# A change to a kernel

A Trainium2 kernel in Tile for eight cores. Each change is traced through the code before it is run; then its result is given, and at the end why.

## The inputs

From the reference program:

~~~python
kernel_name = 'mk_xattn_ffn_d1_seqx_r8_5ba744'
~~~

The reference program's inputs, by name, type and shape, before any split over the cores:

~~~text
x: bfloat16 [16, 256, 128]
ctx_768: bfloat16 [16, 1601, 96]
L0_xattn_Wq: bfloat16 [128, 1024]
L0_xattn_Wk: bfloat16 [96, 1024]
L0_xattn_Wv: bfloat16 [96, 1024]
L0_xattn_Wo: bfloat16 [1024, 128]
L0_xattn_bo: bfloat16 [128]
L0_ffn_router_weight: bfloat16 [32, 128]
L0_ffn_router_bias: bfloat16 [32]
L0_ffn_gate_w: bfloat16 [32, 64, 128]
L0_ffn_up_w: bfloat16 [32, 64, 128]
L0_ffn_down_w: bfloat16 [32, 128, 64]
L0_ffn_shared_gate_w: bfloat16 [128, 128]
L0_ffn_shared_up_w: bfloat16 [128, 128]
L0_ffn_shared_down_w: bfloat16 [128, 128]
~~~

## The kernel

This version passes the check below.

~~~python
from contextlib import ExitStack
from concourse import bass, mybir
from concourse.bass import MemoryType
from concourse.kernels.custom_comms.mesh import tile_mesh_allgather_device
F32 = mybir.dt.float32
F16 = mybir.dt.float16
BF16 = mybir.dt.bfloat16
ALU = mybir.AluOpType
ACTF = mybir.ActivationFunctionType
ENG = mybir.EngineType
PSUM = MemoryType.PSUM
NK = 1601
NT = 13
TAIL = NK - 12 * 128
SHIFT = 64.0
NV = 13
def input_shard_spec():
    s = ("core_a", "core_b", "hbm")
    return {"x": (s, None, None), "ctx_768": (s, None, None)}
class Background:
    def __init__(self):
        self.reset()
    def reset(self):
        self.step = 0
        self.queue = []
        self.pe = self.dve = self.act = 0
        self.credit = 140
        self.forced = False
        self.done = 0
    def add(self, name, gen, due):
        at = next((k for k, i in enumerate(self.queue) if i[3] > due), len(self.queue))
        self.queue.insert(at, [name, gen, self.step, due])
    def run_one(self, item):
        try:
            pe, dve, wait = next(item[1])
            item[2] = self.step + wait
            self.pe -= pe
            self.dve -= dve
        except StopIteration:
            self.queue.remove(item)
    def fill(self, pe, dve):
        self.pe = min(self.pe + pe, pe)
        self.dve = min(self.dve + dve, dve)
        self.act = min(self.act + self.credit, self.credit)
        while self.pe > 0 and self.dve > 0:
            item = next((i for i in self.queue if i[2] <= self.step), None)
            if item is None:
                return
            self.run_one(item)
    def finish(self, name=None):
        while True:
            last = next((i for i in self.queue if i[0] == name), None)
            if not self.queue or (name and last is None):
                return
            self.forced = True
            self.run_one(next(i for i in self.queue if i is last or not name or not i[0].startswith("post")))
            self.forced = False
def kernel(tc, ins, outs):
    nc = tc.nc
    out = outs[0]
    x_d, ctx_d = ins["x"], ins["ctx_768"]
    with ExitStack() as es:
        cp = es.enter_context(tc.tile_pool(name="const", bufs=1))
        wp = es.enter_context(tc.tile_pool(name="work", bufs=3))
        kp = es.enter_context(tc.tile_pool(name="kt", bufs=NV))
        pp = es.enter_context(tc.tile_pool(name="pt", bufs=4))
        dp = es.enter_context(tc.tile_pool(name="dr", bufs=1, space=MemoryType.DRAM))
        ps_s = es.enter_context(tc.tile_pool(name="ps_s", bufs=3, space=PSUM))
        ps_a = es.enter_context(tc.tile_pool(name="ps_a", bufs=2, space=PSUM))
        ps_m = es.enter_context(tc.tile_pool(name="ps_m", bufs=3, space=PSUM))
        es.enter_context(tc.manual_schedule(engines={ENG.PE, ENG.Activation, ENG.DVE, ENG.Pool}))
        vcopy, acopy = nc.vector.tensor_copy, nc.scalar.copy
        def mm_tile(shape, dt=F32):
            return ps_m.tile(shape, dt, tag="mm", name="mm")
        x_sb = cp.tile([128, 4, 128], BF16, name="x_sb")
        ctx_sb = cp.tile([128, 2, NT, 96], BF16, name="ctx_sb")
        wqT = cp.tile([128, 8, 128], BF16, name="wqT")
        wkT = cp.tile([128, 8, 96], BF16, name="wkT")
        wv_sb = cp.tile([96, 1024], BF16, name="wv_sb")
        wo_sb = cp.tile([128, 8, 128], BF16, name="wo_sb")
        bo_sb = cp.tile([128, 128], BF16, name="bo_sb")
        rb_sb = cp.tile([128, 32], BF16, name="rb_sb")
        rwT_sb = cp.tile([128, 1, 32], BF16, name="rwT_sb")
        gT = cp.tile([128, 17, 128], BF16, name="gT")
        uT = cp.tile([128, 17, 128], BF16, name="uT")
        dT = cp.tile([128, 17, 128], BF16, name="dT")
        d_sb = cp.tile([128, 17, 128], BF16, name="d_sb")
        ld = nc.sync.dma_start
        xv = [x_d[0, :, :].rearrange("(p j) h -> p j h", p=128), x_d[1, :, :].rearrange("(j p) h -> p j h", p=128)]
        cv = [ctx_d[b, 0:1536, :].rearrange("(p j) c -> p j c", p=128) for b in range(2)]
        ldt = nc.sync.dma_start_transpose
        ld(out=x_sb[:, 0:2, :], in_=xv[0])
        ld(out=ctx_sb[:, 0, 0:4, :], in_=cv[0][:, 0:4, :])
        ldt(out=wkT[:, 0:4, :], in_=ins["L0_xattn_Wk"][:, 0:512])
        ldt(out=wqT[:, 0:4, :], in_=ins["L0_xattn_Wq"][:, 0:512])
        ld(out=wv_sb[:], in_=ins["L0_xattn_Wv"][:, :])
        ld(out=ctx_sb[:, 0, 4:12, :], in_=cv[0][:, 4:12, :])
        ld(out=ctx_sb[0:TAIL, 0, 12, :], in_=ctx_d[0, 1536:NK, :])
        ldt(out=wkT[:, 4:8, :], in_=ins["L0_xattn_Wk"][:, 512:1024])
        ldt(out=wqT[:, 4:8, :], in_=ins["L0_xattn_Wq"][:, 512:1024])
        ld(out=x_sb[:, 2:4, :], in_=xv[1])
        ld(out=ctx_sb[:, 1, 0:12, :], in_=cv[1])
        ld(out=ctx_sb[0:TAIL, 1, 12, :], in_=ctx_d[1, 1536:NK, :])
        ldt(out=rwT_sb[:], in_=ins["L0_ffn_router_weight"][:, :])
        ld(out=bo_sb[:], in_=ins["L0_xattn_bo"][:].partition_broadcast(128))
        ld(out=rb_sb[:], in_=ins["L0_ffn_router_bias"][:].partition_broadcast(128))
        ld(out=wo_sb[:], in_=ins["L0_xattn_Wo"][:, :].rearrange("(c p) d -> p c d", p=128))
        ld(out=d_sb[:, 0:16, :].rearrange("p c (k i) -> p (c k) i", k=2),
           in_=ins["L0_ffn_down_w"][:, :, :].rearrange("e h i -> h e i"))
        ld(out=d_sb[:, 16, :], in_=ins["L0_ffn_shared_down_w"][:, :])
        for w, (routed, shared) in ((gT, ("gate_w", "shared_gate_w")), (uT, ("up_w", "shared_up_w"))):
            ldt(out=w[:, 0:16, :].rearrange("h c i -> h (c i)").unsqueeze(1),
                in_=ins["L0_ffn_" + routed][:, :, :].rearrange("e i h -> (e i) h"))
            ldt(out=w[:, 16:17, :], in_=ins["L0_ffn_" + shared][:, :])
        ldt(out=dT[:], in_=d_sb[:].rearrange("h c i -> h (c i)"))
        idb = cp.tile([128, 128], BF16, name="idb")
        idh = cp.tile([128, 128], F16, name="idh")
        idf = cp.tile([128, 128], F32, name="idf")
        warm = cp.tile([128, 512], BF16, name="warm")
        nc.vector.memset(warm[:], 0.0)
        nc.gpsimd.memset(idf[:], 0.0)
        nc.gpsimd.affine_select(out=idf[:], in_=idf[:], compare_op=ALU.not_equal, fill=1.0, base=0,
                                pattern=[[-1, 128]], channel_multiplier=1)
        nhalf = cp.tile([128, 4], F32, name="nhalf")
        nc.gpsimd.memset(nhalf[:], -0.5)
        vcopy(out=idb[:], in_=idf[:])
        vcopy(out=idh[:], in_=idf[:])
        def pe_warm(n, cols=512):
            w = ps_a.tile([128, 512], F32, name="acc", tag="acc")
            for _ in range(n):
                nc.tensor.matmul(w[:, 0:cols], warm[:, 0:128], warm[:, 0:cols], start=True, stop=True)
        pe_warm(6)
        def ln_stats(src, mv, t):
            st = wp.tile([128, 6], F32, name="st", tag="st")
            nc.vector.bn_stats(out=st[:], in_=src)
            nc.vector.bn_aggr(out=mv[:, t, :], in_=st[:])
        def ln_rstd(mv, rs, t0, t1):
            nc.vector.tensor_scalar(out=rs[:, t0:t1], in0=mv[:, t0:t1, 1], scalar1=1e-5, scalar2=None, op0=ALU.add)
            nc.gpsimd.tensor_tensor(out=rs[:, t0:t1], in0=rs[:, t0:t1], in1=nhalf[:, t0:t1], op=ALU.pow)
        def ln_apply(dst, src, mv, rs, t):
            nc.vector.tensor_scalar(out=dst, in0=src, scalar1=mv[:, t, 0:1], scalar2=rs[:, t:t + 1],
                                    op0=ALU.subtract, op1=ALU.mult)
        xn = cp.tile([128, 4, 128], F16, name="xn")
        xnT = cp.tile([128, 512], F16, name="xnT")
        mva = cp.tile([128, 4, 2], F32, name="mva")
        rsa = cp.tile([128, 4], F32, name="rsa")
        def ln1_stats(b):
            for t in (2 * b, 2 * b + 1):
                ln_stats(x_sb[:, t, :], mva, t)
            ln_rstd(mva, rsa, 2 * b, 2 * b + 2)
        def ln1_apply(b):
            for t in (2 * b, 2 * b + 1):
                ln_apply(xn[:, t, :], x_sb[:, t, :], mva, rsa, t)
        def ln1_tr(b, eng):
            pt = mm_tile([128, 256], F16)
            for i in range(2):
                nc.tensor.transpose(pt[:, i * 128:(i + 1) * 128], xn[:, 2 * b + i, :], idh[:])
            eng(out=xnT[:, b * 256:(b + 1) * 256], in_=pt[:])
        ctxT = cp.tile([97, 2, NK], BF16, name="ctxT")
        QP = cp.tile([97, 2, 16, 256], F16, name="QP")
        nc.gpsimd.memset(ctxT[96:97, 0, :], SHIFT)
        nc.gpsimd.memset(QP[96:97, 0, 0:2, :], 0.0)
        def ctx_transpose(b, j0, j1, eng):
            pt = mm_tile([96, 1024], BF16)
            for j in range(j0, j1):
                n = 128 if j < 12 else TAIL
                nc.tensor.transpose(pt[:, (j - j0) * 128:(j - j0) * 128 + n], ctx_sb[0:n, b, j, :],
                                    idb[0:n, 0:n])
            n = min(NK, j1 * 128) - j0 * 128
            eng(out=ctxT[0:96, b, j0 * 128:j0 * 128 + n], in_=pt[:, 0:n])
        Am = cp.tile([128, 16, 96], F16, name="Am")
        def a_mm(p0, p1, e1, e2):
            n = p1 - p0
            ms = [mm_tile([128, 4, 96]) for _ in range(2)]
            for p in range(p0, p1):
                for sd in range(2):
                    o = sd * 64
                    nc.tensor.matmul(ms[sd][:, p - p0, :], wqT[o:o + 64, p, :], wkT[o:o + 64, p, :],
                                     start=True, stop=True)
            av = Am[:].rearrange("c (p s) d -> c p s d", s=2)
            for sd, e in enumerate((e1, e2)):
                e(out=av[:, p0:p1, sd, :], in_=ms[sd][:, 0:n, :])
        def q_proj(b, p):
            if (b, p) == (0, 0):
                for i, eng in enumerate((acopy, vcopy)):
                    m = mm_tile([96, 256])
                    nc.tensor.matmul(m[:], Am[:, i, :], xnT[:, 0:256], start=True, stop=True)
                    eng(out=QP[0:96, b, i, :], in_=m[:])
            else:
                m = mm_tile([96, 2, 256])
                for i in range(2):
                    nc.tensor.matmul(m[:, i, :], Am[:, 2 * p + i, :], xnT[:, b * 256:(b + 1) * 256], start=True, stop=True)
                vcopy(out=QP[0:96, b, 2 * p:2 * p + 2, :], in_=m[:])
        VT = {}
        def v_alloc(b, p):
            VT[b, p] = kp.tile([128, NT, 2, 65], F16, name="vt", tag="vt")
            nc.gpsimd.memset(VT[b, p][:, :, :, 64:65], 1.0)
        def v_proj(b, p, c, eng=None):
            v = VT[b, p]
            j0, j1 = 4 * c, min(4 * c + 4, NT)
            n = 128 if c < 3 else TAIL
            m = mm_tile([128, 4, 2, 64])
            for j in range(j0, j1):
                nc.tensor.matmul(m[0:n, j - j0, :, :], ctxT[0:96, b, j * 128:j * 128 + n],
                                 wv_sb[:, p * 128:(p + 1) * 128], start=True, stop=True)
            (eng or vcopy)(out=v[0:n, j0:j1, :, 0:64], in_=m[0:n, 0:j1 - j0, :, :])
        ln1_stats(0)
        ctx_transpose(0, 0, 4, acopy)
        pe_warm(2)
        a_mm(0, 1, acopy, acopy)
        ln1_apply(0)
        ln1_tr(0, vcopy)
        v_alloc(0, 0)
        q_proj(0, 0)
        v_proj(0, 0, 0, acopy)
        pe_warm(2)
        sel = cp.tile([32, 2048], F16, name="sel")
        tiny = cp.tile([128, 32], F32, name="tiny")
        gs_t = [cp.tile([128, 8], F32, name="gs%d" % t) for t in range(4)]
        def late_consts():
            nc.gpsimd.memset(sel[:], 1.0)
            nc.gpsimd.affine_select(out=sel[:], in_=sel[:], compare_op=ALU.is_ge, fill=0.0, base=0,
                                    pattern=[[1, 2048]], channel_multiplier=-64)
            nc.gpsimd.affine_select(out=sel[:], in_=sel[:], compare_op=ALU.is_ge, fill=0.0, base=63,
                                    pattern=[[-1, 2048]], channel_multiplier=64)
            nc.gpsimd.memset(onesf[:], 1.0)
            nc.gpsimd.iota(tiny[:], pattern=[[-1, 32]], base=0, channel_multiplier=0,
                           allow_small_or_imprecise_dtypes=True)
            nc.gpsimd.tensor_scalar(out=tiny[:], in0=tiny[:], scalar1=1e-20, scalar2=0.0, op0=ALU.mult, op1=ALU.add)
            for t in range(4):
                nc.gpsimd.memset(gs_t[t][:], -3e38)
        rwT = cp.tile([128, 32], F32, name="rwT")
        xb = cp.tile([128, 4, 128], F32, name="xb")
        rbf = cp.tile([128, 32], F32, name="rbf")
        def small_prep():
            nc.gpsimd.tensor_scalar(out=rwT[:], in0=rwT_sb[:, 0, :], scalar1=0.5, scalar2=0.0, op0=ALU.mult, op1=ALU.add)
            for t in range(4):
                nc.gpsimd.tensor_tensor(out=xb[:, t, :], in0=x_sb[:, t, :], in1=bo_sb[:], op=ALU.add)
            nc.gpsimd.tensor_scalar(out=rbf[:], in0=rb_sb[:], scalar1=2.0, scalar2=1.0, op0=ALU.mult, op1=ALU.add)
        nc.gpsimd.memset(QP[96:97, 0, 2:16, :], 0.0)
        nc.gpsimd.memset(ctxT[96:97, 1, :], SHIFT)
        nc.gpsimd.memset(QP[96:97, 1, :, :], 0.0)
        bg = Background()
        def g_q(b, p):
            q_proj(b, p)
            yield 262, 598, 0
        def g_v(b, p):
            while bg.done < 8 * b + p - NV + 1:
                yield 0, 0, 1
            v_alloc(b, p)
            for c in range(4):
                v_proj(b, p, c)
                yield (264, 598, 0) if c < 3 else (66, 200, 0)
        def g_start():
            ctx_transpose(0, 4, 8, vcopy)
            yield 264, 600, 0
            v_proj(0, 0, 1)
            yield 264, 598, 0
            ctx_transpose(0, 8, 13, vcopy)
            yield 330, 700, 0
            v_proj(0, 0, 2)
            yield 264, 598, 0
            v_proj(0, 0, 3)
            yield 66, 200, 0
        def g_a(p0, p1):
            a_mm(p0, p1, vcopy, vcopy)
            yield 100 * (p1 - p0), 800, 0
        def g_b1():
            ln1_stats(1)
            yield 0, 700, 3
            ln1_apply(1)
            yield 0, 400, 1
            ln1_tr(1, vcopy)
            yield 131, 330, 0
            for j0, j1 in ((0, 4), (4, 8), (8, 12), (12, 13)):
                ctx_transpose(1, j0, j1, vcopy)
                yield 264, 598, 0
        def g_w():
            late_consts()
            small_prep()
            yield 0, 0, 8
            m = mm_tile([128, 32])
            nc.tensor.matmul(m[:], onesf[:], rwT[:], start=True, stop=True)
            nc.vector.scalar_tensor_tensor(out=rwT[:], in0=m[:], scalar=-1.0 / 128, in1=rwT[:], op0=ALU.mult, op1=ALU.add)
            yield 66, 100, 0
        OT = [cp.tile([128, 8, 128], F16, name="oT%d" % t) for t in range(4)]
        RL = cp.tile([128, 64], F32, name="RL")
        fin_a = cp.tile([128, 386], BF16, name="fin_a")
        fin_b = cp.tile([64, 256], BF16, name="fin_b")
        rl_used = [0]
        class Unit:
            def __init__(self, b, tiles, p):
                self.b, self.tiles, self.p = b, tiles, p
                self.nq = len(tiles)
                self.w = 128 * self.nq
                self.per = 2 // self.nq
                self.q0 = (tiles[0] % 2) * 128
                self.steps = [list(range(j, min(j + self.per, 12))) for j in range(0, 12, self.per)] + [[12]]
                self.acc = None
                self.sims, self.pts = {}, {}
            def rows(self, i):
                return 128 if self.steps[i][0] < 12 else TAIL
            def sim(self, i):
                if i == 0:
                    bg.finish("q%d_%d" % (self.b, self.p))
                s = ps_s.tile([128, self.per, 2, self.w], F32, name="s", tag="s")
                n = self.rows(i)
                for k, j in enumerate(self.steps[i]):
                    nc.tensor.matmul(s[0:n, k, :, :], ctxT[:, self.b, j * 128:j * 128 + n],
                                     QP[:, self.b, 2 * self.p:2 * self.p + 2, self.q0:self.q0 + self.w],
                                     start=True, stop=True)
                self.sims[i] = s
            def exp(self, i):
                n, nj = self.rows(i), len(self.steps[i])
                pt = pp.tile([128, self.per, 2, self.w], BF16, name="pt", tag="pt")
                nc.scalar.activation(out=pt[0:n, 0:nj, :, :], in_=self.sims.pop(i)[0:n, 0:nj, :, :], func=ACTF.Exp,
                                     scale=0.125)
                self.pts[i] = pt
            def av(self, i):
                if self.acc is None:
                    bg.finish("v%d_%d" % (self.b, self.p))
                    self.acc = ps_a.tile([128, 4, 128], F32, name="acc", tag="acc")
                n, pt = self.rows(i), self.pts.pop(i)
                for k, j in enumerate(self.steps[i]):
                    for h in range(2):
                        for t in range(self.nq):
                            nc.tensor.matmul(self.acc[:, h * self.nq + t, 0:65], pt[0:n, k, h, t * 128:t * 128 + 128],
                                             VT[self.b, self.p][0:n, j, h, :],
                                             start=(j == 0 and h == 0 and t == 0), stop=(j == 12),
                                             skip_group_check=True)
                if i == len(self.steps) - 1:
                    self.norm()
            def norm(self):
                bg.done += 1
                nq, ns = self.nq, 2 * self.nq
                rl = RL[:, rl_used[0]:rl_used[0] + ns]
                rl_used[0] += ns
                nc.vector.reciprocal(out=rl, in_=self.acc[:, 0:ns, 64])
                on = wp.tile([128, 2, 2, 64], F16, name="on", tag="on")
                nc.vector.tensor_tensor(
                    out=on[:, 0:nq, :, :].rearrange("q t h d -> q h t d"),
                    in0=self.acc[:, 0:ns, 0:64].rearrange("q (h t) d -> q h t d", t=nq),
                    in1=rl.rearrange("q (h t) -> q h t", t=nq).unsqueeze(3).to_broadcast([128, 2, nq, 64]),
                    op=ALU.mult)
                def g():
                    yield 0, 100, 3
                    tp = mm_tile([128, nq, 128], F16)
                    for i in range(nq):
                        nc.tensor.transpose(tp[:, i, :], on[:, i, :, :], idh[:])
                    for i, t in enumerate(self.tiles):
                        vcopy(out=OT[t][:, self.p, :], in_=tp[:, i, :])
                    yield 66 * nq, 200 * nq, 0
                bg.add("fin%d_%d" % (self.tiles[0], self.p), g(), -1)
        posts = {}
        def post_bufs(nt, key):
            n = nt * 128
            if key in posts:
                posts[key]["routed"] = 0
                return posts[key]
            posts[key] = dict(
                key=key, nt=nt, n=n, routed=0,
                x1=cp.tile([128, nt, 128], F32, name="x1" + key),
                xn2=cp.tile([128, nt, 128], F32, name="xn2" + key),
                xnTf=cp.tile([128, n], F32, name="xnTf" + key),
                xnTh=cp.tile([128, n], F16, name="xnTh" + key),
                wT=cp.tile([32, n], F16, name="wT" + key),
                hid=cp.tile([128, 17, n], F16, name="hid" + key),
                mv=cp.tile([128, 2, 2], F32, name="mv" + key),
                rs=cp.tile([128, 2], F32, name="rs" + key))
            if key != "t":
                posts[key]["wd"] = dp.tile([32, n], F16, name="wd" + key)
                posts[key]["wb"] = cp.tile([128, 16, n], F16, name="wb" + key)
            return posts[key]
        def wo_mm(y, t, c):
            nc.tensor.matmul(y, OT[t][:, c, :], wo_sb[:, c, :], start=(c == 0), stop=(c == 7))
        def x1_stats(B, i, t, y):
            nc.vector.tensor_tensor(out=B["x1"][:, i, :], in0=y, in1=xb[:, t, :], op=ALU.add)
            ln_stats(B["x1"][:, i, :], B["mv"], i)
        def x1_transpose(B):
            tp = mm_tile([128, 512])
            for i in range(B["nt"]):
                nc.tensor.transpose(tp[:, i * 128:(i + 1) * 128], B["xn2"][:, i, :], idf[:])
            return tp[:, 0:B["n"]]
        def g_wo(B, tiles):
            for i, t in enumerate(tiles):
                y = mm_tile([128, 128])
                for c in range(4):
                    wo_mm(y[:], t, c)
                yield 264, 0, 0
                for c in range(4, 8):
                    wo_mm(y[:], t, c)
                x1_stats(B, i, t, y[:])
                yield 264, 500, 0
            nt = len(tiles)
            ln_rstd(B["mv"], B["rs"], 0, nt)
            yield 0, 100, 3
            for i in range(nt):
                ln_apply(B["xn2"][:, i, :], B["x1"][:, i, :], B["mv"], B["rs"], i)
            yield 0, 200 * nt, 4
            tp = x1_transpose(B)
            vcopy(out=B["xnTh"][:], in_=tp)
            vcopy(out=B["xnTf"][:], in_=tp)
            yield 132 * nt, 400 * nt, 3
        def router_logits(B):
            lg = mm_tile([128, B["nt"], 32])
            for i in range(B["nt"]):
                nc.tensor.matmul(lg[:, i, :], B["xnTf"][:, i * 128:(i + 1) * 128], rwT[:], start=True, stop=True)
            return lg
        def router_tanh(B, lg, scale=1.0):
            th = wp.tile([128, B["nt"], 32], F32, name="rth", tag="rth")
            nc.scalar.activation(out=th[:], in_=lg[:], func=ACTF.Tanh, scale=scale)
            return th
        def router_pick(B, th, t, scale):
            nt = B["nt"]
            def tl(name, shape, dt=F32):
                return wp.tile([128] + shape, dt, name=name, tag=name)
            v = nc.vector
            sf = tl("sf", [nt, 32])
            v.tensor_tensor(out=sf[:], in0=th[:], in1=rbf[:].unsqueeze(1).to_broadcast([128, nt, 32]), op=ALU.add)
            yield
            m8 = tl("m8", [nt, 4, 8])
            for i in range(nt):
                for g in range(4):
                    v.max(out=m8[:, i, g, :], in_=sf[:, i, g * 8:(g + 1) * 8])
            yield
            g8 = tl("g8", [nt, 8])
            for i in range(nt):
                v.tensor_tensor(out=gs_t[t + i][:, 0:4], in0=m8[:, i, :, 0], in1=m8[:, i, :, 1], op=ALU.add)
            sc = tl("sc", [nt, 32])
            v.tensor_scalar(out=sc[:], in0=th[:], scalar1=1.0, scalar2=None, op0=ALU.add)
            yield
            for i in range(nt):
                v.max(out=g8[:, i, :], in_=gs_t[t + i][:])
            yield
            tm = tl("tm", [nt, 32])
            for i in range(nt):
                v.scalar_tensor_tensor(out=tm[:, i, :].rearrange("p (g e) -> p g e", g=4),
                                       in0=gs_t[t + i][:, 0:4].unsqueeze(2).to_broadcast([128, 4, 8]),
                                       scalar=g8[:, i, 1:2],
                                       in1=sf[:, i, :].rearrange("p (g e) -> p g e", g=4),
                                       op0=ALU.is_ge, op1=ALU.mult)
            yield
            v.tensor_tensor(out=tm[:], in0=tm[:], in1=tiny[:].unsqueeze(1).to_broadcast([128, nt, 32]), op=ALU.add)
            yield
            t8 = tl("t8", [nt, 8])
            for i in range(nt):
                v.max(out=t8[:, i, :], in_=tm[:, i, :])
            yield
            ws = tl("wsel", [nt, 32])
            sm = tl("sm", [nt])
            for i in range(nt):
                v.scalar_tensor_tensor(out=ws[:, i, :], in0=tm[:, i, :], scalar=t8[:, i, 3:4], in1=sc[:, i, :],
                                       op0=ALU.is_ge, op1=ALU.mult, accum_out=sm[:, i:i + 1])
            yield
            v.tensor_scalar(out=sm[:], in0=sm[:], scalar1=2e-20, scalar2=None, op0=ALU.add)
            yield
            v.reciprocal(out=sm[:], in_=sm[:])
            yield
            wh = tl("wh", [nt, 32], F16)
            for i in range(nt):
                v.tensor_scalar(out=wh[:, i, :], in0=ws[:, i, :], scalar1=sm[:, i:i + 1], scalar2=scale, op0=ALU.mult,
                                op1=ALU.mult)
            B["wh"] = wh
        def router_T(B, tp, eng):
            for i in range(B["nt"]):
                nc.tensor.transpose(tp[:, i * 128:(i + 1) * 128], B["wh"][:, i, :], idh[:])
            eng(out=B["wT"][:], in_=tp)
        def g_router(B, t):
            lg = router_logits(B)
            yield 100, 0, 1
            th = router_tanh(B, lg)
            yield 0, 0, 1
            for _ in router_pick(B, th, t, 1.25):
                yield 0, 150 * B["nt"], 1
            yield 0, 150, 3
            tp = mm_tile([32, 512], F16)
            router_T(B, tp[:, 0:B["n"]], vcopy)
            nc.sync.dma_start(out=B["wd"][:], in_=B["wT"][:])
            wv_ = B["wd"][:].rearrange("(c k) n -> k c n", k=2)
            for k in range(2):
                nc.sync.dma_start(out=B["wb"][k * 64:(k + 1) * 64, :, :], in_=wv_[k].partition_broadcast(64))
            B["routed"] = bg.step + 15
            yield 66 * B["nt"], 330, 0
        def chunk_gu(g, u, B, c):
            nc.tensor.matmul(g, gT[:, c, :], B["xnTh"][:], start=True, stop=True)
            nc.tensor.matmul(u, uT[:, c, :], B["xnTh"][:], start=True, stop=True)
        def g_chunk(B, cs):
            n, m = B["n"], len(cs)
            while bg.act < 0 and not bg.forced:
                yield 0, 0, 1
            bg.act -= 264
            gu = mm_tile([128, 2, m, n])
            for i, c in enumerate(cs):
                chunk_gu(gu[:, 0, i, :], gu[:, 1, i, :], B, c)
            yield n * m, 0, 2
            th = wp.tile([128, m, n], F32, name="th", tag="th")
            nc.scalar.activation(out=th[:], in_=gu[:, 0], func=ACTF.Tanh, scale=0.5)
            t1 = wp.tile([128, m, n], F32, name="t1", tag="t1")
            nc.vector.scalar_tensor_tensor(out=t1[:], in0=th[:], scalar=1.0, in1=gu[:, 0], op0=ALU.add, op1=ALU.mult)
            yield 0, m * n + 80, 0
            h = B["hid"][:, cs[0]:cs[0] + m, :]
            if cs == [16]:
                nc.vector.scalar_tensor_tensor(out=h, in0=t1[:], scalar=0.5, in1=gu[:, 1], op0=ALU.mult, op1=ALU.mult)
            else:
                nc.vector.tensor_tensor(out=h, in0=t1[:], in1=gu[:, 1], op=ALU.mult)
            yield 0, m * n + 80, 0
        def g_hid(B):
            while not B["routed"] or (B["routed"] > bg.step and not bg.forced):
                yield 0, 0, 1
            for c in range(0, 16, 4):
                nc.vector.tensor_tensor(out=B["hid"][:, c:c + 4, :], in0=B["hid"][:, c:c + 4, :],
                                        in1=B["wb"][:, c:c + 4, :], op=ALU.mult)
                yield 0, 2 * B["n"] + 66, 0
        def g_down(B, i, t):
            y = mm_tile([128, 128])
            for c in range(17):
                nc.tensor.matmul(y[:], B["hid"][:, c, i * 128:(i + 1) * 128], dT[:, c, :],
                                 start=(c == 0), stop=(c == 16))
                if c % 6 == 5:
                    yield 400, 0, 0
            nc.vector.tensor_tensor(out=fin_a[:, t * 128:(t + 1) * 128], in0=y[:], in1=B["x1"][:, i, :], op=ALU.add)
            yield 330, 200, 0
        def add_post(tiles, key, due):
            B = post_bufs(len(tiles), key)
            m = 256 // B["n"]
            todo = [[16]] + [list(range(c, c + m)) for c in range(0, 16, m)]
            busy = [0]
            def chunks(second):
                while todo:
                    while second and not bg.forced and any(i[0][0] == "v" for i in bg.queue):
                        yield 0, 0, 1
                    if todo:
                        busy[0] += 1
                        yield from g_chunk(B, todo.pop(0))
                        busy[0] -= 1
            def body():
                while busy[0] or todo:
                    yield 0, 0, 1
                yield from g_hid(B)
                for i, t in enumerate(tiles):
                    yield from g_down(B, i, t)
            def head():
                yield from g_wo(B, tiles)
                for second in (False, True):
                    bg.add("post" + key, chunks(second), due)
                bg.add("post" + key, body(), due)
                yield from g_router(B, tiles[0])
            bg.add("head" + key, head(), -1)
        onesf = cp.tile([128, 128], F32, name="onesf")
        def check_sums():
            cl = wp.tile([128, 64], F32, name="cl", tag="cl", bufs=1)
            bad = wp.tile([128, 1], F32, name="bad", tag="bad", bufs=1)
            nc.vector.tensor_scalar(out=cl[:], in0=RL[:], scalar1=1e-30, scalar2=1e20, op0=ALU.max, op1=ALU.min)
            nc.vector.scalar_tensor_tensor(out=cl[:], in0=cl[:], scalar=1.0, in1=RL[:], op0=ALU.mult,
                                           op1=ALU.not_equal, accum_out=bad[:])
            tot = ps_a.tile([128, 1], F32, name="acc", tag="acc")
            nc.tensor.matmul(tot[:], onesf[:], bad[:], start=True, stop=True)
            return tot
        def flag_sums(tot):
            nc.scalar.copy(out=fin_a[:, 384:386], in_=tot[:].to_broadcast([128, 2]))
        def tail_ffn(y, t):
            B = post_bufs(1, "t")
            x1 = B["x1"][:, 0, :]
            xh = wp.tile([128, 128], F16, name="xh", tag="xh", bufs=1)
            acopy(out=x1, in_=y)
            ln_stats(y, B["mv"], 0)
            ln_rstd(B["mv"], B["rs"], 0, 1)
            pe_warm(4, 256)
            tf = mm_tile([128, 128])
            nc.tensor.transpose(tf[:], x1, idf[:])
            acopy(out=B["xnTf"][:], in_=tf[:])
            pe_warm(3, 256)
            lg = router_logits(B)
            tot = check_sums()
            ln_apply(xh[:], x1, B["mv"], B["rs"], 0)
            th = router_tanh(B, lg, B["rs"][:, 0:1])
            flag_sums(tot)
            gather_a()
            pe_warm(5, 256)
            tp = mm_tile([128, 128], F16)
            nc.tensor.transpose(tp[:], xh[:], idh[:])
            vcopy(out=B["xnTh"][:], in_=tp[:])
            pick = router_pick(B, th, t, 2.5)
            G, W = {}, {}
            def gate(k):
                cs = [16] if k == 4 else list(range(4 * k, 4 * k + 4))
                m = len(cs)
                g = ps_s.tile([128, 4, 128], F32, name="s", tag="s")
                for i, c in enumerate(cs):
                    nc.tensor.matmul(g[:, i, :], gT[:, c, :], B["xnTh"][:], start=True, stop=True)
                sg = wp.tile([128, 4, 128], F16, name="sg", tag="sg", bufs=5)
                G[k] = [cs, sg, g[:, 1:2, :]]
                if k == 4:
                    up(k)
                nc.scalar.activation(out=sg[:, 0:m, :], in_=g[:, 0:m, :], func=ACTF.Silu)
            def up(k):
                if k != 4:
                    G[k][2] = ps_m.tile([128, 4, 128], F32, name="mm", tag="mm")[:]
                for i, c in enumerate(G[k][0]):
                    nc.tensor.matmul(G[k][2][:, i, :], uT[:, c, :], B["xnTh"][:], start=True, stop=True)
            def gu(k):
                gate(k)
                up(k)
            def ucopy(k):
                us = wp.tile([128, 4, 128], F16, name="us", tag="us", bufs=2)
                acopy(out=us[:], in_=G[k][2])
                G[k][2] = us[:]
            def t2(k):
                cs, sg, u = G[k]
                m = len(cs)
                nc.vector.tensor_tensor(out=B["hid"][:, cs[0]:cs[0] + m, :], in0=sg[:, 0:m, :], in1=u, op=ALU.mult)
            def wb(k):
                w = ps_s.tile([128, 4, 128], F32, name="s", tag="s")
                for i in range(4):
                    c = 4 * k + i
                    nc.tensor.matmul(w[:, i, :], sel[:, c * 128:(c + 1) * 128], B["wT"][:], start=True, stop=True)
                W[k] = wp.tile([128, 4, 128], F16, name="wbt", tag="wbt", bufs=4)
                acopy(out=W[k][:], in_=w[:])
            def hid(k, i0=0, i1=4):
                h = B["hid"][:, 4 * k + i0:4 * k + i1, :]
                nc.vector.tensor_tensor(out=h, in0=h, in1=W[k][:, i0:i1, :], op=ALU.mult)
            gate(4)
            gu(0)
            gu(1)
            ucopy(0)
            gu(2)
            ucopy(1)
            yd = ps_a.tile([64, 2, 128], F32, name="acc", tag="acc")
            for j in range(2):
                nc.tensor.matmul(yd[:, j, :], idf[:].rearrange("k (m j) -> k j m", j=2)[:, j, :], x1, start=(j == 0),
                                 stop=False, skip_group_check=True)
            gate(3)
            for _ in range(7):
                next(pick)
            t2(4)
            for _ in pick:
                pass
            tp = ps_a.tile([32, 512], F16, name="acc", tag="acc")
            router_T(B, tp[:, 0:128], vcopy)
            up(3)
            t2(0)
            def down(k):
                for c in G[k][0]:
                    h = B["hid"][:, c, :].rearrange("i (m j) -> i j m", j=2)
                    for j in range(2):
                        nc.tensor.matmul(yd[:, j, :], h[:, j, :], dT[:, c, :], start=False, stop=(c == 15),
                                         skip_group_check=True)
            wb(0)
            t2(1)
            wb(1)
            t2(2)
            hid(0)
            pe_warm(1)
            wb(2)
            down(4)
            wb(3)
            hid(1)
            t2(3)
            down(0)
            hid(2)
            hid(3, 0, 2)
            hid(3, 2, 4)
            down(1)
            down(2)
            down(3)
            acopy(out=fin_b[:], in_=yd[:].rearrange("m j h -> m (j h)"))
        every_a = cp.tile([128, 8, 386], BF16, name="every_a")
        every_b = cp.tile([64, 8, 256], BF16, name="every_b")
        ov = out[:, :, :].rearrange("(r b) (j p) h -> b j p r h", r=8, p=128, j=2)
        groups = [list(range(8))]
        def gather_a():
            tile_mesh_allgather_device(tc, every_a[:], fin_a[:], "R p f -> S p R f", replica_groups=groups)
            nc.sync.dma_start(out=out[:, :, :].rearrange("(r b) (p j) h -> b p r (j h)", r=8, p=128)[0],
                              in_=every_a[:, :, 0:256])
            nc.sync.dma_start(out=ov[1, 0], in_=every_a[:, :, 256:384])
        def gather_b():
            tile_mesh_allgather_device(tc, every_b[:], fin_b[:], "R p f -> S p R f", replica_groups=groups)
            nc.sync.dma_start(out=out[:, :, :].rearrange("(r b) (j m k) h -> b j m r (k h)", r=8, j=2, k=2)[1, 1],
                              in_=every_b[:])
        def true_max():
            zt = cp.tile([128, 97], F16, name="zt")
            nc.vector.memset(zt[:], 0.0)
            for b in range(2):
                for h in range(16):
                    for j in range(2):
                        mx = wp.tile([128, 4], F32, name="mx", tag="mx")
                        for c in range(4):
                            n = min(512, NK - 512 * c)
                            sc = ps_s.tile([128, 512], F32, name="s", tag="s")
                            nc.tensor.matmul(sc[:, 0:n], QP[0:96, b, h, j * 128:(j + 1) * 128],
                                             ctxT[0:96, b, c * 512:c * 512 + n], start=True, stop=True)
                            nc.vector.tensor_reduce(out=mx[:, c:c + 1], in_=sc[:, 0:n], op=ALU.max,
                                                    axis=mybir.AxisListType.X)
                        m1 = wp.tile([128, 1], F32, name="m1", tag="m1")
                        nc.vector.tensor_reduce(out=m1[:], in_=mx[:], op=ALU.max, axis=mybir.AxisListType.X)
                        nc.vector.tensor_scalar(out=zt[:, 96:97], in0=m1[:], scalar1=-1.0 / SHIFT, scalar2=None,
                                                op0=ALU.mult)
                        tp = mm_tile([97, 128], F16)
                        nc.tensor.transpose(tp[:], zt[:], idh[:])
                        vcopy(out=QP[96:97, b, h, j * 128:(j + 1) * 128], in_=tp[96:97, :])
        def run(guarded):
            units = [Unit(0, [0, 1], p) for p in range(8)] + [Unit(1, [2], p) for p in range(8)] + \
                    [Unit(1, [3], p) for p in range(8)]
            flat = [(u, i) for u in units for i in range(len(u.steps))]
            bg.reset()
            rl_used[0] = 0
            if guarded:
                true_max()
                bg.add("v0_0", g_v(0, 0), 1)
            else:
                bg.add("start", g_start(), 1)
                bg.add("a1", g_a(1, 4), 8)
                bg.add("a2", g_a(4, 8), 40)
                bg.add("b1", g_b1(), 70)
                bg.add("w", g_w(), 90)
                for p in range(8):
                    if p:
                        bg.add("q0_%d" % p, g_q(0, p), 13 * p - 3)
                    bg.add("q1_%d" % p, g_q(1, p), 102 + 7 * p - 3)
            for p in range(8):
                if p:
                    bg.add("v0_%d" % p, g_v(0, p), 13 * p - 3)
                bg.add("v1_%d" % p, g_v(1, p), 104 + 7 * p - 2)
            flat[0][0].sim(0)
            flat[1][0].sim(1)
            if not guarded:
                pe_warm(2)
            late = None
            for s, (u, i) in enumerate(flat):
                bg.step = s
                ui = units.index(u)
                if ui == 8 and i == 5:
                    bg.finish("fin0_7")
                    add_post([0, 1], "b0", 110)
                if ui == 16 and i == 5:
                    bg.finish("fin2_7")
                    add_post([2], "b1a", 170)
                u.exp(i)
                if s + 2 < len(flat):
                    flat[s + 2][0].sim(flat[s + 2][1])
                if late:
                    late[0].av(late[1])
                bg.fill(*((165, 440) if u.b == 0 else (300, 480 if ui < 12 else 650)))
                late = (u, i)
            bg.finish()
            v, k = late
            quick = wp.tile([128, 1], F32, name="quick", tag="quick", bufs=1)
            nc.scalar.activation(out=quick[:], in_=nhalf[:, 0:1], func=ACTF.Silu)
            v.av(k)
            yw = mm_tile([128, 128])
            nc.tensor.matmul(yw[:], idb[:], x_sb[:, 3, :], start=True, stop=False)
            nc.tensor.matmul(yw[:], idb[:], bo_sb[:], start=False, stop=False)
            for c in range(7):
                nc.tensor.matmul(yw[:], OT[3][:, c, :], wo_sb[:, c, :], start=False, stop=False)
            bg.finish()
            nc.tensor.matmul(yw[:], OT[3][:, 7, :], wo_sb[:, 7, :], start=False, stop=True)
            tail_ffn(yw[:], 3)
            gather_b()
        run(False)
        unsafe = cp.tile([1, 1], mybir.dt.int32, name="unsafe")
        nc.vector.tensor_reduce(out=unsafe[:], in_=every_a[0:1, :, 384], op=ALU.max, axis=mybir.AxisListType.X)
        rv = nc.values_load(unsafe[0:1, 0:1], min_val=0, max_val=1 << 20)
        with tc.If(rv > 0, preferred_fallthrough_block=False):
            run(True)
~~~

## The check

Each version is built for the chip and then run in the instruction-level simulator with its race detector on. The run must end, and the outputs must be finite and agree with the reference within bounds. A version can fail by a data race, a semaphore race, a deadlock, NaN or inf, wrong values, a read of memory that it has not written, or a refusal by the build. The simulator fills memory that was never written with NaN and refuses most reads of bytes that still belong to an earlier tile. Tile gives a tile its slot at its first write; tiles of one tag take their slots in the order in which the code first writes them, while other ready work may be reordered; a deadlock over slots is found when the kernel is built.

## Change 1, to the kernel above

~~~diff
--- before.py
+++ after.py
@@ -472,7 +472,7 @@
             yield 0, 0, 1
             for _ in router_pick(B, th, t, 1.25):
                 yield 0, 150 * B["nt"], 1
-            yield 0, 150, 3
+            yield 0, 150, 5
             tp = mm_tile([32, 512], F16)
             router_T(B, tp[:, 0:B["n"]], vcopy)
             nc.sync.dma_start(out=B["wd"][:], in_=B["wT"][:])
@@ -710,12 +710,12 @@
             else:
                 bg.add("start", g_start(), 1)
                 bg.add("a1", g_a(1, 4), 8)
-                bg.add("a2", g_a(4, 8), 40)
+                bg.add("a2", g_a(4, 8), 30)
                 bg.add("b1", g_b1(), 70)
                 bg.add("w", g_w(), 90)
                 for p in range(8):
                     if p:
-                        bg.add("q0_%d" % p, g_q(0, p), 13 * p - 3)
+                        bg.add("q0_%d" % p, g_q(0, p), 13 * p - 6)
                     bg.add("q1_%d" % p, g_q(1, p), 102 + 7 * p - 3)
             for p in range(8):
                 if p:
@@ -740,7 +740,7 @@
                     flat[s + 2][0].sim(flat[s + 2][1])
                 if late:
                     late[0].av(late[1])
-                bg.fill(*((165, 440) if u.b == 0 else (300, 480 if ui < 12 else 650)))
+                bg.fill(*((300, 700) if ui == 0 else (165, 440) if u.b == 0 else (300, 480 if ui < 12 else 650)))
                 late = (u, i)
             bg.finish()
             v, k = late
~~~

### Trace

1. Hunks in order.
 - `g_router`: `yield 0, 150, 3` becomes `yield 0, 150, 5`. It alters the wait before the transpose of `B["wh"]` into an "mm" tile.
 - `bg.add("a2", g_a(4, 8), 40)` becomes due 30. It touches `Am` pairs 4..7 and two "mm" tiles.
 - `q0_p` due goes from `13 * p - 3` to `13 * p - 6`. It touches `Am[:, 2p]`, `Am[:, 2p+1]`, `xnT`, `QP[:, 0, 2p:2p+2]` and one "mm" tile.
 - `bg.fill` gets (300, 700) for `ui == 0`. It alters how much background work is written per step in unit 0.
 No shape, pool or new name is altered.

2. Router wait. The item becomes ready two steps later. The transpose still follows the loop over `router_pick`, which ends with `B["wh"] = wh`. `B["routed"]` is still set by the same generator, and `g_hid` spins on `while not B["routed"]`. Could a forced finish spin for ever? The named finish on a unit skips only "post" items, and the final `bg.finish()` takes the first queue item; head items have due -1, so they precede post items and get forced to the end. That question closes on `self.queue.insert(at, ...)` ordering by due.

3. a2 at due 30. Its consumers are `q0_4`..`q0_7` and the `q1_p` items. New `q0_p` dues are 7, 20, 33, 46, 59, 72, 85 for p = 1..7. `q0_4` at 46 lies behind 30, so pairs 4..7 are written before they are read. `q1_0` is at 99, behind it as well. Safe here.

4. q0 dues against a1. `a1` keeps `bg.add("a1", g_a(1, 4), 8)` and writes `Am` pairs 1..3, heads 2..7. Does `q0_1` still come behind it? Old due was 13 - 3 = 10, behind 8. New due is 13 - 6 = 7, which is less than 8. `add` does `at = next((k for k, i in enumerate(self.queue) if i[3] > due), len(self.queue))`; when `q0_1` arrives the queue is start(1), a1(8), a2(30), b1(70), w(90), and the first due above 7 is a1. So the queue becomes start, q0_1, a1, a2, ... `q0_2` (20) and `q0_3` (33) stay behind a1.

5. Can a1 still be run first by `fill`? `fill` takes the first item whose ready step is at most `self.step`. All are added at step 0, so all are ready, and `g_start` yields wait 0 each time. By hand with the new rates:
 - s=0: (300, 700); the first two start yields, 264/600 and 264/598, leave (-228, -498).
 - s=1: (72, 202); the third, 330/700, leaves (-258, -498).
 - s=2: (42, 202); the fourth, 264/598, leaves (-222, -396).
 - s=3: (78, 304); the fifth, 66/200, leaves (12, 104). Both are positive, so the loop goes on: `next` raises StopIteration and start is removed, then the first ready item is `q0_1`.
 So `q_proj(0, 1)` is written at s=3, before any `a_mm(1, 4)`. A named finish would also walk the queue from the front, and unit 1's first `sim` is only written at s=11.

6. What does `q_proj(0, 1)` read? It takes the else branch: `nc.tensor.matmul(m[:, i, :], Am[:, 2 * p + i, :], xnT[...])` with p=1, so `Am[:, 2, :]` and `Am[:, 3, :]`. The only earlier write of `Am` is `a_mm(0, 1, acopy, acopy)`, whose `av[:, p0:p1, sd, :]` covers heads 0 and 1 only. `Am` is a `cp` tile with `bufs=1` and has no memset. The kernel puts PE, Activation, DVE and Pool under `tc.manual_schedule`, so trace order is kept; a dependency from a later write to an earlier read can only hold the write back. The matmul therefore reads bytes that nothing has written: 128 partitions of two 96-element F16 rows.

7. Consequence. Those bytes are NaN in the simulator, so `QP[0:96, 0, 2:4, :]` would get NaN and unit 1's scores after it. The read itself comes first. Nothing in the guarded path rewrites `QP[0:96]`.

8. Faster fill in unit 0. Unit 0's `av` at j=4 needs `v_proj(0, 0, 1)`, written at s=0; chunks 2 and 3 are written at s=2 and s=3, well ahead of j=8 and j=12. `ctxT` columns from 512 are written at s=0, after the issue of `sim` 2 and before `sim` 4 at s=2; columns from 1024 come at s=1, before `sim` 8 at s=6. No fault there.

9. Weighing. The forecast rests on one certain fault on every schedule: `q0_1` with due 7 overtakes `a1` with due 8 and reads `Am` heads 2 and 3 before they are written. It should be met as a read of never-written memory; the same fault could be reported as the NaN that follows from it. The other three edits look harmless.

Verdict before the run: it reads memory that it has not written, or goes out of bounds (chance of passing: 3 in 100).

### Result

The version read memory that it had not written, or went out of bounds.

~~~text
concourse.bass_interp.WorkerFailure: Worker process crashed during simulation: 1 (exit code 1), 2 (exit code 1), 3 (exit code 1), 4 (exit code 1), 5 (exit code 1), 6 (exit code 1), 7 (exit code 1), 8 (exit code 1)
Worker 1 raised RuntimeError: Attempt to read data for sbuf tensor Am_183 (id: 30) accessed memory that's uninitialized
(The other workers' errors are in this exception's `raised`, and on stderr.)
~~~

## Trying a fix

Steps 4 to 6 of the trace found this fault: `Am_183` in the message is the tile `Am`, read by `q0_1` (due 7) at heads 2 and 3 before `a1` (due 8) has written them. A repair must queue `a1` first; moving its due to 6 keeps every due that the change chose.

~~~diff
--- before.py
+++ after.py
@@ -710,5 +710,5 @@
             else:
                 bg.add("start", g_start(), 1)
-                bg.add("a1", g_a(1, 4), 8)
+                bg.add("a1", g_a(1, 4), 6)
                 bg.add("a2", g_a(4, 8), 30)
                 bg.add("b1", g_b1(), 70)
~~~

The queue becomes start (1), `a1` (6), `q0_1` (7), and `a1` never waits before `a_mm`, so heads 2 to 7 are written first in both `fill` and `finish`. `a2` at 30 still precedes `q0_4` at 46, and `b1` at 70 has about ten pieces of work between it and `q1_0` at 99 to cover its waits. The remaining risk is that the altered pace holds too many "mm" tiles at once; that seems small. Chance of passing: 87 in 100.

The patched version passed the check.

The run confirms that with `a1` due 6 the check passes; the patched version was not run on a chip. The patch cures the fault: `a_mm(1, 4)` is now issued before `q_proj(0, 1)` reads its heads. It gives up no part of the change. By the insertion rule a due of `13 * p - 5` for the `q0` items should also do (not run), since a tie at 8 goes behind `a1`, but it gives back one step of the change. The pass tests all hunks together, none alone.

## Why change 1 failed

The deciding rule is in the code. `Background.add` inserts an item before the first one with a larger due, and `fill` runs the first ready item. Under `tc.manual_schedule` the trace order that results is kept, and a dependency from a read to a later write can only hold the write back. In the first kernel `q0_1` had due 10, behind 8, which protected these lines.

The results on a chip could not be relied on either (not run): the code projects heads 2 and 3 of batch 0 with whatever the SBUF held, and the guarded path rewrites only row 96 of `QP`.

The trace in hindsight. The forecast of the trace was right. Step 4 decided it by comparing the two dues, and step 6 tied the order to the heads. The credit sums of step 5 recount correctly, down to (12, 104) at step 3 of the schedule.

Step 4 is false in one detail: "the queue is start(1), a1(8), a2(30), b1(70), w(90)". The loop's p = 0 trip has already added `q1_0` at 102 - 3 = 99, so that item stands there too; the insertion point does not change.

Step 3 overstates the consumers of `a2`: of the `q1_p` items only `q1_4` to `q1_7` read pairs 4..7, and its conclusion holds.

The result settles the alternative left open in step 9: the read was refused before any NaN was reported. No step named a second fault, and the run of the patched version, which keeps all of the change's edits, showed none.

To carry over. When due values in a priority queue of background work are moved, compare each consumer's new due with that of the item that writes its input, because the queue fixes trace order and nothing else here makes the producer come first. An item added later with an equal due goes behind the earlier one. A smaller due is not enough where the producer yields a wait before its write, since `fill` may run a ready consumer past it.
